# Moving the high-part copy of the hidden activations to the scalar engine in the closing shared-expert tiles, and finishing slot routing one step earlier

A Trainium2 kernel in raw Bass, reviewed for correctness before it was run.

## The reference

~~~python
import numpy as np
import jax
import jax.numpy as jnp
def _softmax(x, axis=-1):
    return jax.nn.softmax(x, axis=axis)
def _gelu(x):
    return jax.nn.gelu(x, approximate=True)
def _silu(x):
    return jax.nn.silu(x)
def _sigmoid(x):
    return jax.nn.sigmoid(x)
def _layernorm(x, axis=-1, eps=1e-05):
    m = jnp.mean(x, axis=axis, keepdims=True)
    v = jnp.var(x, axis=axis, keepdims=True)
    return (x - m) / jnp.sqrt(v + eps)
def _scatter_add(tgt, idx, src, axis=0):
    return tgt.at[idx].add(src)
def _segment_sum(src, seg, n):
    return jax.ops.segment_sum(src, seg, n)
kernel_name = 'mk_seq_postln_d1_jaxref_r4_50937c'
def setup_inputs(seed: int=0):
    np.random.seed(seed)
    _w = jnp.asarray
    def _L0_attn_setup():
        import jax, jax.numpy as jnp
        import numpy as np
        D_MODEL, N_HEADS = (256, 16)
        D_H = D_MODEL // N_HEADS
        D_HR = D_H // 2
        D_LATENT = 64
        THETA = 10000.0
        def rope(x, theta=THETA):
            S, d = (x.shape[-2], x.shape[-1])
            inv = theta ** (-jnp.arange(0, d, 2, dtype=jnp.float32) / d)
            ang = jnp.arange(S, dtype=jnp.float32)[:, None] * inv
            cos, sin = (jnp.cos(ang), jnp.sin(ang))
            x1, x2 = (x[..., 0::2], x[..., 1::2])
            r1 = x1 * cos - x2 * sin
            r2 = x1 * sin + x2 * cos
            return jnp.stack([r1, r2], axis=-1).reshape(x.shape)
        key = jax.random.key(seed)
        ks = jax.random.split(key, 9)
        s = lambda fan_in: 1.0 / np.sqrt(fan_in)
        return {'x': jax.random.normal(ks[0], (4, 512, D_MODEL), jnp.float32), 'W_DQ': jax.random.normal(ks[1], (D_MODEL, D_LATENT), jnp.float32) * s(D_MODEL), 'W_UQ': jax.random.normal(ks[2], (D_LATENT, N_HEADS * D_H), jnp.float32) * s(D_LATENT), 'W_QR': jax.random.normal(ks[3], (D_LATENT, N_HEADS * D_HR), jnp.float32) * s(D_LATENT), 'W_DKV': jax.random.normal(ks[4], (D_MODEL, D_LATENT), jnp.float32) * s(D_MODEL), 'W_UK': jax.random.normal(ks[5], (D_LATENT, N_HEADS * D_H), jnp.float32) * s(D_LATENT), 'W_UV': jax.random.normal(ks[6], (D_LATENT, N_HEADS * D_H), jnp.float32) * s(D_LATENT), 'W_KR': jax.random.normal(ks[7], (D_MODEL, D_HR), jnp.float32) * s(D_MODEL), 'W_O': jax.random.normal(ks[8], (N_HEADS * D_H, D_MODEL), jnp.float32) * s(N_HEADS * D_H)}
    _L0_attn_in = _L0_attn_setup()
    def _L0_ffn_setup():
        import jax, jax.numpy as jnp
        import numpy as np
        B, S, DIM = (4, 512, 256)
        E, K, HID = (8, 2, 1024)
        key = jax.random.key(seed)
        ks = jax.random.split(key, 8)
        init = lambda k, sh: jax.random.normal(k, sh, jnp.float32) * 0.02
        return {'x': jax.random.normal(ks[0], (B, S, DIM), jnp.float32), 'gate_w': init(ks[1], (DIM, E)), 'gate_b': jnp.zeros((E,), jnp.float32), 'w1': init(ks[2], (E, DIM, HID)), 'b1': jnp.zeros((E, HID), jnp.float32), 'w2': init(ks[3], (E, HID, DIM)), 'b2': jnp.zeros((E, DIM), jnp.float32), 'ws1': init(ks[4], (DIM, HID)), 'bs1': jnp.zeros((HID,), jnp.float32), 'ws2': init(ks[5], (HID, DIM)), 'bs2': jnp.zeros((DIM,), jnp.float32)}
    _L0_ffn_in = _L0_ffn_setup()
    _d = {'L0_attn_x': _L0_attn_in['x'], 'L0_attn_W_DQ': _L0_attn_in['W_DQ'], 'L0_attn_W_UQ': _L0_attn_in['W_UQ'], 'L0_attn_W_QR': _L0_attn_in['W_QR'], 'L0_attn_W_DKV': _L0_attn_in['W_DKV'], 'L0_attn_W_UK': _L0_attn_in['W_UK'], 'L0_attn_W_UV': _L0_attn_in['W_UV'], 'L0_attn_W_KR': _L0_attn_in['W_KR'], 'L0_attn_W_O': _L0_attn_in['W_O'], 'L0_ffn_gate_w': _L0_ffn_in['gate_w'], 'L0_ffn_gate_b': _L0_ffn_in['gate_b'], 'L0_ffn_w1': _L0_ffn_in['w1'], 'L0_ffn_b1': _L0_ffn_in['b1'], 'L0_ffn_w2': _L0_ffn_in['w2'], 'L0_ffn_b2': _L0_ffn_in['b2'], 'L0_ffn_ws1': _L0_ffn_in['ws1'], 'L0_ffn_bs1': _L0_ffn_in['bs1'], 'L0_ffn_ws2': _L0_ffn_in['ws2'], 'L0_ffn_bs2': _L0_ffn_in['bs2']}
    _x0 = _d['L0_attn_x']
    _d['L0_attn_x'] = jax.random.normal(jax.random.fold_in(jax.random.key(seed), 1), (8, 512, 256), dtype=_x0.dtype)
    del _x0
    return _d
def reference(L0_attn_x, L0_attn_W_DQ, L0_attn_W_UQ, L0_attn_W_QR, L0_attn_W_DKV, L0_attn_W_UK, L0_attn_W_UV, L0_attn_W_KR, L0_attn_W_O, L0_ffn_gate_w, L0_ffn_gate_b, L0_ffn_w1, L0_ffn_b1, L0_ffn_w2, L0_ffn_b2, L0_ffn_ws1, L0_ffn_bs1, L0_ffn_ws2, L0_ffn_bs2):
    def _L0_attn_ref(x, W_DQ, W_UQ, W_QR, W_DKV, W_UK, W_UV, W_KR, W_O):
        import jax, jax.numpy as jnp
        import numpy as np
        D_MODEL, N_HEADS = (256, 16)
        D_H = D_MODEL // N_HEADS
        D_HR = D_H // 2
        D_LATENT = 64
        THETA = 10000.0
        def rope(x, theta=THETA):
            S, d = (x.shape[-2], x.shape[-1])
            inv = theta ** (-jnp.arange(0, d, 2, dtype=jnp.float32) / d)
            ang = jnp.arange(S, dtype=jnp.float32)[:, None] * inv
            cos, sin = (jnp.cos(ang), jnp.sin(ang))
            x1, x2 = (x[..., 0::2], x[..., 1::2])
            r1 = x1 * cos - x2 * sin
            r2 = x1 * sin + x2 * cos
            return jnp.stack([r1, r2], axis=-1).reshape(x.shape)
        B, S, _ = x.shape
        d_qk = D_H + D_HR
        c_q = x @ W_DQ
        Qc = (c_q @ W_UQ).reshape(B, S, N_HEADS, D_H).transpose(0, 2, 1, 3)
        Qr = (c_q @ W_QR).reshape(B, S, N_HEADS, D_HR).transpose(0, 2, 1, 3)
        Qr = rope(Qr)
        c_kv = x @ W_DKV
        Kc = (c_kv @ W_UK).reshape(B, S, N_HEADS, D_H).transpose(0, 2, 1, 3)
        Kr = rope((x @ W_KR)[:, None, :, :])
        Kr = jnp.broadcast_to(Kr, (B, N_HEADS, S, D_HR))
        V = (c_kv @ W_UV).reshape(B, S, N_HEADS, D_H).transpose(0, 2, 1, 3)
        Q = jnp.concatenate([Qc, Qr], axis=-1)
        K = jnp.concatenate([Kc, Kr], axis=-1)
        scores = jnp.einsum('bhqd,bhkd->bhqk', Q, K)
        scores = jnp.clip(scores, -80.0, 80.0)
        causal = jnp.tril(jnp.ones((S, S), dtype=bool))
        scores = jnp.where(causal, scores, -jnp.inf)
        weights = jax.nn.softmax(scores / jnp.sqrt(jnp.float32(d_qk)), axis=-1)
        attn = jnp.einsum('bhqk,bhkd->bhqd', weights, V)
        attn = attn.transpose(0, 2, 1, 3).reshape(B, S, N_HEADS * D_H)
        return attn @ W_O
    def _L0_ffn_ref(x, gate_w, gate_b, w1, b1, w2, b2, ws1, bs1, ws2, bs2):
        import jax, jax.numpy as jnp
        import numpy as np
        B, S, DIM = (4, 512, 256)
        E, K, HID = (8, 2, 1024)
        orig_shape = x.shape
        xf = x.reshape(-1, DIM)
        logits = xf @ gate_w + gate_b
        top_w, top_i = jax.lax.top_k(logits, K)
        gw = jax.nn.softmax(top_w, axis=-1).astype(xf.dtype)
        combine = (gw[:, :, None] * jax.nn.one_hot(top_i, E, dtype=xf.dtype)).sum(axis=1)
        out = jnp.zeros_like(xf)
        for e in range(E):
            h = jax.nn.gelu(xf @ w1[e] + b1[e], approximate=False)
            out = out + combine[:, e:e + 1] * (h @ w2[e] + b2[e])
        shared = jax.nn.gelu(xf @ ws1 + bs1, approximate=False) @ ws2 + bs2
        return (out + shared).reshape(orig_shape)
    x = L0_attn_x
    x = _layernorm(x + _L0_attn_ref(x, L0_attn_W_DQ, L0_attn_W_UQ, L0_attn_W_QR, L0_attn_W_DKV, L0_attn_W_UK, L0_attn_W_UV, L0_attn_W_KR, L0_attn_W_O), axis=-1)
    x = _layernorm(x + _L0_ffn_ref(x, L0_ffn_gate_w, L0_ffn_gate_b, L0_ffn_w1, L0_ffn_b1, L0_ffn_w2, L0_ffn_b2, L0_ffn_ws1, L0_ffn_bs1, L0_ffn_ws2, L0_ffn_bs2), axis=-1)
    return x
_drawn_inputs = setup_inputs
def setup_inputs(seed=0):
    import zlib
    import numpy as np
    out = dict(_drawn_inputs(seed))
    spreads = {'L0_ffn_gate_b': (0.0, 0.1),
     'L0_ffn_b1': (0.0, 0.311),
     'L0_ffn_b2': (0.0, 0.1),
     'L0_ffn_bs1': (0.0, 0.1),
     'L0_ffn_bs2': (0.0, 0.1)}
    factors = {}
    for name, (base, spread) in spreads.items():
        noise = np.random.default_rng([zlib.crc32(name.encode()), seed]).standard_normal(out[name].shape)
        drawn = base * np.exp(spread * noise) if base else spread * noise
        out[name] = jnp.asarray(drawn.astype(out[name].dtype))
    for name, factor in factors.items():
        out[name] = (out[name] * factor).astype(out[name].dtype)
    return out
~~~

## The kernel before

This version passed the check below.

Parts that the change does not touch are left out, as marked.

~~~python
from contextlib import ExitStack
import numpy as np
import concourse.bass as bass
from concourse import mybir
F32 = mybir.dt.float32
F32R = mybir.dt.float32r
I32 = mybir.dt.int32
ALU = mybir.AluOpType
ACT = mybir.ActivationFunctionType
AX_X = mybir.AxisListType.X
P = 128
B, S, D = 8, 512, 256
T = B * S
NT = T // P
H, DH, DR = 16, 16, 8
LAT = 64
SLOT = 32
HG = P // SLOT
G = H // HG
KB = S // P
DC = D // P
SCALE = 1.0 / float(np.sqrt(np.float32(DH + DR)))
E, HID = 8, 1024
TOP = 2
TS = 512
TILES = TOP * T // TS + E - 1
SLOTS = TILES * TS
CLIP = 80.0
EPS = 1e-5
COLS = [S - P * j for j in range(KB)]
AT = [0, S, 2 * S, S + COLS[1]]
EW = sum(COLS)
SCORE_AT = [0, S, 3 * S - COLS[2], 2 * S]
SCORE_FROM = [0, P, 2 * P, 2 * P]
PARTS = 3
AHEAD = 3
def attention(nc, x, xT, w_down, w_q, w_kv, w_kr, w_o, rope, masks, res, slots_in):
    C_AT, KR_AT, FLIP_AT, KRB_AT, V_AT = 0, 1, 3, 3, 15
    QA_AT, QB_AT, KK_AT = {5: 0, 7: 1, 8: 2, 10: 3}, {5: 0, 7: 1, 8: 2, 10: 3}, {5: 0, 7: 1, 8: 2, 10: 3}
    HIGH_AT, LOW_AT = {6: (0,), 8: (1,), 15: (2, 3)}, {7: (0,), 8: (1,), 15: (2, 3)}
    O_AT = {12: 0, 13: 1}
    PLACE_AT = {0: 1, 1: 2, 2: 3}
    with ExitStack() as ctx:
        def sb(name, shape, dt=F32):
            return ctx.enter_context(nc.sbuf_tensor(name, shape, dt))
        def sem(name):
            return ctx.enter_context(nc.semaphore(name))
        xt = sb("xt", [P, DC, S])
        wd = sb("wd", [P, DC, 2 * LAT])
        QW = G * 2 * P
        KW = G * P + D
# ... lines 52 to 79 left out
        ps = ctx.enter_context(nc.psum_tensor("ps", [P, 8, S], F32))
        SC, PROJ, PV = 0, 3, 6
# ... lines 82 to 100 left out
        CONSTS = 9
        PICKED = HG * (DH + 1)
        STACK = 16 * 2 * PARTS
# ... lines 104 to 156 left out
        def _(pe):
# ... lines 158 to 236 left out
            def batch(b, first=False, last=False):
                for h in range(H):
                    if h + AHEAD < H:
                        scores(b, h + AHEAD)
                    elif not last:
                        scores(b + 1, h + AHEAD - H)
                    if h == C_AT and not last:
# ... lines 244 to 285 left out
                    if h % HG == 0 and h:
                        turn(b, h // HG - 1)
                    elif h == 0 and not first:
                        turn(b - 1, G - 1)
            pe.wait_ge(down_in, 32)
# ... lines 291 to 318 left out
        def _(act):
            def latents(b):
                act.wait_ge(c_ready, b + 1)
                act.activation(c2[0:LAT, 0, :], ps[0:LAT, PROJ, :], ACT.Copy).then_inc(chi_done, 1)
                act.activation(c2[LAT:P, 1, :], ps[LAT:P, PROJ, :], ACT.Copy).then_inc(chi_done, 1)
            def stack_latents(b):
                act.wait_ge(clo_done, 2 * b + 2)
                act.dma_start(c2[LAT:P, 0, :].bitcast(F32), clo[0:LAT, :].bitcast(F32)).then_inc(c_stacked, 16)
                act.dma_start(c2[0:LAT, 1, :].bitcast(F32), clo[LAT:P, :].bitcast(F32)).then_inc(c_stacked, 16)
            def values(b, first=False):
                for n in range(2):
# ... lines 330 to 332 left out
                    act.activation(vnext[:, 2 * n:2 * n + 2, :, :],
                                   ps[:, PROJ + 1 + n, :].rearrange("p (t h d) -> p t h d", t=2, h=H),
                                   ACT.Copy).then_inc(v_done, 1)
            def place_values(b, g, first=False):
                if not first:
                    act.wait_ge(pv_done, H * (b - 1) + HG * (g + 1))
                act.wait_ge(v_done, 2 * b + 2)
                act.activation(v[:, :, HG * g:HG * (g + 1), 0:DH],
                               vnext[:, :, HG * g:HG * (g + 1), :], ACT.Copy).then_inc(v_placed, 1)
            def high_parts(b, g, first=False):
                n = G * b + g
# ... lines 344 to 346 left out
                act.wait_ge(q_done, n + 1)
                act.activation(qhi[:, g % 2, :], qt[:, g % 2, :], ACT.Copy).then_inc(hi_done, 1)
                act.wait_ge(k_read, n + 1)
                act.activation(khi[:, g % 2, :], kt[:, g % 2, :], ACT.Copy).then_inc(hi_done, 1)
            def exps(b, h, first=False):
                act.wait_ge(s01_ready, H * b + h + 1)
# ... lines 353 to 358 left out
            def outputs(b, g, first=False):
                act.wait_ge(pv_done, H * b + HG * (g + 1))
                if not (first and g < 2):
                    act.wait_ge(turned, G * b + g - 1)
                act.activation(ot[:, g % 2, :], ps[:, PV + g % 2, :], ACT.Copy).then_inc(ot_done, 1)
            def flips(b):
                for c in range(DC):
                    act.wait_ge(flipped, DC * b + c + 1)
                    act.activation(on[:, c, :], ps[:, PROJ + c, :], ACT.Copy).then_inc(on_done, 1)
            def batch(b, first=False, last=False):
                for h in range(H):
                    if h + AHEAD < H:
                        exps(b, h + AHEAD, first)
                    elif not last:
                        exps(b + 1, h + AHEAD - H)
                    if h % HG == 0 and h:
                        outputs(b, h // HG - 1, first)
                    elif h == 0 and not first:
                        outputs(b - 1, G - 1)
                    if h in PLACE_AT:
# ... lines 379 to 392 left out
            act.wait_ge(consts_in, 16 * CONSTS)
            act.activation(wkv2[:, :], e[:, 1, 0:KW], ACT.Copy).then_inc(whi_done, 1)
            act.activation(wq2[:, :], e[:, 0, 0:QW], ACT.Copy).then_inc(whi_done, 1)
            stack_latents(0)
            values(0, first=True)
# ... lines 398 to 412 left out
        def _(pool):
# ... lines 414 to 427 left out
            def batch(b, first=False, last=False):
                for h in range(H):
                    if h + AHEAD < H:
                        mask(b, h + AHEAD)
                    elif not last:
                        mask(b + 1, h + AHEAD - H)
                    if h in QB_AT and not last:
# ... lines 435 to 454 left out
        def _(dve):
# ... lines 456 to 534 left out
            def batch(b, first=False, last=False):
                for h in range(H):
                    if h + AHEAD < H:
                        clip(b, h + AHEAD)
                    elif not last:
                        clip(b + 1, h + AHEAD - H)
                    if h % HG == 1 and h > HG:
                        normalise(b, h // HG - 1, first)
                    elif h == 1 and not first:
                        normalise(b - 1, G - 1)
                    if h == C_AT and not last:
# ... lines 546 to 594 left out
def experts(nc, res, slots_in, slots_out, w1, w2, b1, b2, gate_w, gate_b, masks, numbers, out):
    C = TS // P
    HC = HID // P
    HEAD = 4
    LAST = HEAD + TILES
    END = T // TS + TILES
    PIECE = DC * HID // HC * 2
    HALF = HC // 2
    RANKS = 4
    with ExitStack() as ctx:
        def sb(name, shape, dt=F32):
            return ctx.enter_context(nc.sbuf_tensor(name, shape, dt))
        def sem(name):
            return ctx.enter_context(nc.semaphore(name))
        w1raw, w2raw = sb("w1raw", [P, DC, HID]), sb("w2raw", [P, HC, D])
        w1hi, w1lo = sb("w1hi", [P, 2, DC, HID], F32R), sb("w1lo", [P, 2, DC, HID], F32R)
        w2hi, w2lo = sb("w2hi", [P, 2, HC, D], F32R), sb("w2lo", [P, 2, HC, D], F32R)
        bias1, bias2 = sb("bias1", [P, 2, HC]), sb("bias2", [P, 2, D])
        rows = sb("rows", [P, 2, C, D])
        xhi, xlo = sb("xhi", [P, 2, DC, TS], F32R), sb("xlo", [P, 2, DC, TS], F32R)
        yT = sb("yT", [P, 2, DC, TS])
        lt = sb("lt", [E, 2, TS])
        h = sb("h", [P, 2, TS])
        hhi, hlo = sb("hhi", [P, 2, TS], F32R), sb("hlo", [P, 2, TS], F32R)
        ys = sb("ys", [P, 2, C, D])
        ident, before, ones = sb("ident", [P, P]), sb("before", [P, P]), sb("ones", [P, P])
        nums = sb("nums", [P, E + TILES])
        gw, gb = sb("gw", [P, DC, E]), sb("gb", [P, E])
        logits = sb("logits", [P, NT, E])
        first, second, both = sb("first", [P, NT, E]), sb("second", [P, NT, E]), sb("both", [P, NT, E])
        work = sb("work", [P, NT, E])
        total, upto, zero = sb("total", [P, E, NT]), sb("upto", [P, E, NT]), sb("zero", [P, E * NT])
        best, pick, next_best = sb("best", [P, NT]), sb("pick", [P, NT]), sb("next_best", [P, NT])
        gap, den = sb("gap", [P, NT]), sb("den", [P, NT])
        wt = sb("wt", [P, TOP, NT])
        slotf, slot = sb("slotf", [P, TOP, NT]), sb("slot", [P, TOP, NT], I32)
        count, tiles_i, tiles_f = sb("count", [P, E]), sb("tiles_i", [P, E], I32), sb("tiles_f", [P, E])
        tiles_upto, base = sb("tiles_upto", [P, E]), sb("base", [P, E])
        passed, owner, owner_i = sb("passed", [P, TILES, E]), sb("owner", [P, TILES]), sb("owner_i", [P, TILES], I32)
        back = sb("back", [P, 4, TOP, D])
        bn, mv = sb("bn2", [P, 2, 6]), sb("mv2", [P, 2, 2])
        var, rstd, minus_half = sb("var2", [P, 2]), sb("rstd2", [P, 2]), sb("minus_half2", [P, 1])
        fin = sb("fin", [P, 4, D])
        ps = ctx.enter_context(nc.psum_tensor("ps2", [P, 8, 512], F32))
        consts_in, minus_set = sem("consts_in2"), sem("minus_set")
        gt_ready, gt_done, lg_ready, lg_done = sem("gt_ready"), sem("gt_done"), sem("lg_ready"), sem("lg_done")
        lt_ready, lt_done = sem("lt_ready"), sem("lt_done")
        route_step, gap_done, gap_exp, both_done, ranks_ready, slots_known = (
            sem("route_step"), sem("gap_done"), sem("gap_exp"), sem("both_done"), sem("ranks_ready"), sem("slots_known"))
        sent = [sem(f"sent{n}") for n in range(2)]
        GROUP = 16 * TOP * C
        w1_in, w2_in, b_in, x_in = sem("w1_in"), sem("w2_in"), sem("b_in"), sem("x_in2")
        w_hi, w_lo = sem("w_hi"), sem("w_lo")
        tr_ready, xhi_done, xlo_done = sem("tr_ready"), sem("xhi_done"), sem("xlo_done")
        m1_ready, gelu_done, hhi_done, h_done = sem("m1_ready"), sem("gelu_done"), sem("hhi_done"), sem("h_done")
        y_ready, ysum, y_done, y_out = sem("y_ready"), sem("ysum"), sem("y_done"), sem("y_out")
        back_in = [sem(f"back_in{n}") for n in range(4)]
        c_step, var_done, rstd_done, fin_done = sem("c_step"), sem("var_done2"), sem("rstd_done2"), sem("fin_done")
        fin_out = [sem(f"fin_out{n}") for n in range(4)]
        block = ctx.enter_context(nc.Block())
        CONSTS = 6
        def slots_tile(dram, at):
            return dram.rearrange("s d -> (s d)")[bass.ds(at, TS * D)].rearrange("(p c d) -> p c d", p=P, c=C)
        def is_shared(s):
            return s < HEAD or s >= LAST
        def tokens(s):
            n = (s if s < HEAD else s - TILES) * C
            return range(n, n + C)
        LAG = 4
        LASTS = END - LAST
        @block.sync
        def _(sp):
            def load_w1(src):
                sp.dma_start(w1raw[:, :, :], src).then_inc(w1_in, 16)
            def load_w2(src):
                sp.dma_start(w2raw[:, :, :], src).then_inc(w2_in, 16)
            def load_b(e, u):
                sp.dma_start(bias1[:, u, :], b1[bass.ds(e, 1)].rearrange("e p c -> p (e c)")).then_inc(b_in, 16)
                sp.dma_start(bias2[:, u, :], b2[bass.ds(e, 1), :].to_broadcast([P, D])).then_inc(b_in, 16)
            def w1_of(e):
                return w1[bass.ds(e, 1)].rearrange("e (k p) n -> p (e k) n", p=P)
            def w2_of(e):
                return w2[bass.ds(e, 1)].rearrange("e (c p) n -> p (e c) n", p=P)
            for dst, src in ((ident, masks[:, 1, :]), (before, masks[:, 2, :]), (ones, masks[:, 3, :]),
                             (nums, numbers), (gw, gate_w.rearrange("(k p) e -> p k e", p=P)),
                             (gb, gate_b.rearrange("(a e) -> a e", a=1).to_broadcast([P, E]))):
                sp.dma_start(dst[:], src).then_inc(consts_in, 16)
            load_w1(w1_of(E))
            load_w2(w2_of(E))
            load_b(E, 1)
            def prefetch(s, u, shared_next=False):
                r = s + 1 - HEAD
                at = r * TS * D if isinstance(r, int) else sp.snap(r * (TS * D))
                e = E if shared_next else sp.value_load(owner_i[0:1, bass.ds(r, 1)], min_val=0, max_val=E - 1)
                sp.wait_ge(w_lo, HC * r + HALF)
                load_w1(w1_of(e))
                if not shared_next:
                    sp.wait_ge(x_in, 16 * r)
                    sp.wait_ge(tr_ready, 2 * s)
                    sp.dma_start(rows[:, 1 - u, :, :], slots_tile(slots_in, at)).then_inc(x_in, 16)
                sp.wait_ge(w_lo, HC * r + HC)
                load_w2(w2_of(e))
                sp.wait_ge(y_done, s)
                sp.wait_ge(b_in, 32 * (r + 1))
                load_b(e, 1 - u)
                return r
            def store(s, u):
                r = s - HEAD
                at = r * TS * D if isinstance(r, int) else sp.snap(r * (TS * D))
                sp.wait_ge(y_out, 16 * r + 32)
                sp.wait_ge(y_done, s + 1)
                sp.dma_start(slots_tile(slots_out, at), ys[:, u, :, :]).then_inc(y_out, 16)
            sp.sem_inc(y_out, 32)
            sp.wait_ge(slots_known, 1)
            e = sp.value_load(owner_i[0:1, 0:1], min_val=0, max_val=E - 1)
            sp.wait_ge(w_lo, HALF)
            load_w1(w1_of(e))
            sp.wait_ge(w_lo, HC)
            load_w2(w2_of(e))
            sp.wait_ge(b_in, 32)
# ... lines 715 to 719 left out
            with sp.Fori(0, (TILES - 3) // 2) as i:
                for u in (1, 0):
                    s = HEAD + 2 * i + (1 if u else 2)
                    prefetch(s, u)
                    store(s - 1, 1 - u)
            prefetch(LAST - 2, 1)
            store(LAST - 3, 0)
            prefetch(LAST - 1, 0, shared_next=True)
            store(LAST - 2, 1)
            store(LAST - 1, 0)
            for t in range(NT):
                sp.wait_ge(fin_done, t + 1)
# ... lines 732 to 735 left out
        def _(pe):
            pe.wait_ge(consts_in, 16 * CONSTS)
            Q = NT // C
# ... lines 739 to 778 left out
            def up(s, u, w, c, load=None):
                if c == 0:
                    pe.wait_ge(xhi_done, 2 * s + 2)
                    pe.wait_ge(xlo_done, 2 * s + 2)
                    if load is not None:
                        pe.wait_ge(w_lo, HC * load + HALF)
                cols = slice(c * P, (c + 1) * P)
                n = 0
# ... lines 787 to 791 left out
            def down(s, u, w, c, load=None):
                if c == 0 and load is not None:
                    pe.wait_ge(w_lo, HC * load + HC)
                pe.wait_ge(h_done, HC * s + c + 1)
                for q in range(C):
                    to = ps[:, 2 + 2 * u + q // 2, (q % 2) * D:(q % 2) * D + D]
                    for n, (a, b) in enumerate(((hhi, w2hi), (hhi, w2lo), (hlo, w2hi))):
                        mm = pe.matmul(to, a[:, c % 2, q * P:(q + 1) * P], b[:, w, c, :],
                                       start=c == 0 and n == 0 and q % 2 == 0, stop=c == HC - 1 and n == 2,
                                       skip_group_check=True)
                if c == HC - 1:
                    mm.then_inc(y_ready, 1)
            def tile(s, u, w, load, nxt, routing=False):
                nonlocal is_shared_now
                for c in range(HC):
                    if c < HC - 1:
                        up(s, u, w, c + 1)
                    elif nxt:
                        up(s + 1, nxt[0], nxt[1], 0, nxt[2])
                    down(s, u, w, c, load)
# ... lines 812 to 820 left out
            for s in range(HEAD):
                tile(s, s % 2, 1, 0, ((s + 1) % 2, 1, 0, True) if s < HEAD - 1 else (0, 0, 1, False), routing=s == 0)
            with pe.Fori(0, (TILES - 1) // 2) as i:
                for u in range(2):
                    s, load = HEAD + 2 * i + u, 2 * i + u + 1
                    tile(s, u, u, load, (1 - u, 1 - u, load + 1, False))
            tile(LAST - 1, 0, 0, TILES, (1, 1, TILES + 1, True))
            for s in range(LAST, END):
                tile(s, s % 2, 1, TILES + 1, ((s + 1) % 2, 1, TILES + 1, True) if s < END - 1 else None)
        def split(eng, load, w, c, lo):
            if c < HALF:
                k, cols = c // 2, slice((c % 2) * 512, (c % 2) * 512 + 512)
                raw, hi, low = w1raw[:, k, cols], w1hi[:, w, k, cols], w1lo[:, w, k, cols]
            else:
                n = 2 * (c - HALF)
                raw, hi, low = w2raw[:, n:n + 2, :], w2hi[:, w, n:n + 2, :], w2lo[:, w, n:n + 2, :]
            if lo:
                eng.wait_ge(w_hi, HC * load + c + 1)
                eng.tensor_tensor(low, raw, hi.bitcast(F32), ALU.subtract).then_inc(w_lo, 1)
            else:
                if c == 0:
                    eng.wait_ge(w1_in, 16 * (load + 1))
                if c == HALF:
                    eng.wait_ge(w2_in, 16 * (load + 1))
                eng.activation(hi, raw, ACT.Copy).then_inc(w_hi, 1)
        @block.scalar
        def _(act):
            Q = NT // C
            for q in range(Q + 1):
                if q < Q:
                    act.wait_ge(gt_ready, 2 * q + 2)
                    if q >= 2:
                        act.wait_ge(lt_ready, q - 1)
                    act.activation(yT[:, q % 2, 0, :], ps[:, 2 * (q % 2), :], ACT.Copy).then_inc(gt_done, 1)
                    act.activation(yT[:, q % 2, 1, :], ps[:, 2 * (q % 2) + 1, :], ACT.Copy).then_inc(gt_done, 1)
                if q >= 1:
                    act.wait_ge(lt_ready, q)
                    if q >= 3:
                        act.wait_ge(lg_ready, q - 2)
                    act.activation(lt[:, (q - 1) % 2, :], ps[0:E, 4 + (q - 1) % 2, :], ACT.Copy).then_inc(lt_done, 1)
                if q >= 4:
                    for c in range(2 * (q - 4), min(2 * (q - 3), HC)):
                        split(act, 0, 1, c, False)
            def turned(s, u):
                for k in range(DC):
                    act.wait_ge(tr_ready, 2 * s + k + 1)
                    act.activation(xhi[:, u, k, :], ps[:, 6 + k, :], ACT.Copy).then_inc(xhi_done, 1)
            def tile(s, u, w, nxt=None, load=None, routing=False):
                for c in range(HC):
                    act.wait_ge(m1_ready, HC * s + c + 1)
                    if c == 0:
                        act.wait_ge(b_in, 32 * bias_loads)
                    act.activation(h[:, c % 2, :], ps[:, c % 2, :], ACT.Gelu, bias=bias1[:, w, c:c + 1]).then_inc(gelu_done, 1)
                    if c == 4 and nxt:
                        turned(s + 1, 1 - u)
                    if c == 4 and routing:
                        act.wait_ge(gap_done, 1)
                        act.activation(gap[:, :], gap[:, :], ACT.Exp).then_inc(gap_exp, 1)
                    if load is not None:
                        if c == 0:
                            act.wait_ge(y_ready, s)
                        split(act, load[0], load[1], c, False)
            turned(0, 0)
            for s in range(HEAD):
                bias_loads = 1
                tile(s, s % 2, 1, True, (1, 0) if s == HEAD - 1 else None, routing=s == 0)
            with act.Fori(0, (TILES - 1) // 2) as i:
                for u in range(2):
                    bias_loads = 2 * i + u + 2
                    tile(HEAD + 2 * i + u, u, u, True, (2 * i + u + 2, 1 - u))
            bias_loads = TILES + 1
            tile(LAST - 1, 0, 0, True, (TILES + 1, 1))
            bias_loads = TILES + 2
            for s in range(LAST, END):
                tile(s, s % 2, 1, s < END - 1)
        @block.gpsimd
        def _(pool):
            pool.memset(minus_half[:, :], -0.5).then_inc(minus_set, 1)
            pool.wait_ge(minus_set, 1)
            pool.wait_ge(slots_known, 1)
            for t in range(NT):
                for n in range(TOP):
                    pool.indirect_dma_start(slots_in, bass.IndirectOffsetOnAxis(ap=slot[:, n, t:t + 1], axis=0),
                                            res[:, t, :], None).then_inc(sent[t // C % 2], 16)
                if t % C == C - 1 and t >= C:
                    pool.wait_ge(sent[(t // C - 1) % 2], GROUP * ((t // C - 1) // 2 + 1))
            def fetch(t):
                if t >= 4:
                    pool.wait_ge(c_step, 4 * (t - 4) + 2)
                for n in range(TOP):
                    pool.indirect_dma_start(back[:, t % 4, n, :], None, slots_out,
                                            bass.IndirectOffsetOnAxis(ap=slot[:, n, t:t + 1], axis=0)).then_inc(back_in[t % 4], 16)
            def root(t):
                pool.wait_ge(var_done, t + 1)
                pool.tensor_tensor(rstd[:, t % 2:t % 2 + 1], var[:, t % 2:t % 2 + 1], minus_half[:, :], ALU.pow).then_inc(rstd_done, 1)
            pool.wait_ge(y_out, 16 * TILES + 32)
            for t in range(NT + 4):
                if t < NT:
                    fetch(t)
                if t >= 4:
                    root(t - 4)
        @block.vector
        def _(dve):
            steps = 0
            def step(ins):
                nonlocal steps
                ins.then_inc(route_step, 1)
                steps += 1
                dve.wait_ge(route_step, steps)
            def over(ap, n):
                return ap.unsqueeze(2).to_broadcast([P, ap.shape[1], n])
            def across(ap, n):
                return ap.unsqueeze(1).to_broadcast([P, n, ap.shape[1]])
            dve.wait_ge(consts_in, 16 * CONSTS)
            for q in range(NT // C):
                dve.wait_ge(lg_ready, q + 1)
                dve.tensor_tensor(logits[:, C * q:C * (q + 1), :],
                                  ps[:, 6 + q % 2, 0:C * E].rearrange("p (c e) -> p c e", c=C),
                                  across(gb[:, :], C), ALU.add).then_inc(lg_done, 1)
                if q >= 4:
                    for c in range(2 * (q - 4), 2 * (q - 3)):
                        split(dve, 0, 1, c, True)
            rev = across(nums[:, 0:E], NT)
            def choose(values, top, into):
                step(dve.tensor_reduce(top[:, :], values[:, :, :], AX_X, ALU.max))
                step(dve.tensor_tensor(work[:, :, :], values[:, :, :], over(top[:, :], E), ALU.is_equal))
                step(dve.tensor_tensor(work[:, :, :], work[:, :, :], rev, ALU.mult))
                step(dve.tensor_reduce(pick[:, :], work[:, :, :], AX_X, ALU.max))
                step(dve.tensor_tensor(into[:, :, :], work[:, :, :], over(pick[:, :], E), ALU.is_equal))
            def route(c):
                if c == 0:
                    dve.wait_ge(lg_done, NT // C)
                    choose(logits, best, first)
                    step(dve.scalar_tensor_tensor(both[:, :, :], first[:, :, :], -3.0e38, logits[:, :, :], ALU.mult, ALU.add))
                    choose(both, next_best, second)
                    step(dve.tensor_tensor(gap[:, :], next_best[:, :], best[:, :], ALU.subtract))
                    dve.tensor_tensor(both[:, :, :], first[:, :, :], second[:, :, :], ALU.add).then_inc(both_done, 1)
                    dve.sem_inc(gap_done, 1)
                elif c == 2:
                    step(dve.memset(zero[:, :], 0.0))
                    dve.wait_ge(ranks_ready, 1)
                    step(dve.tensor_copy(total[:, :, :], ps[:, RANKS, NT * E:2 * NT * E].rearrange("p (t e) -> p e t", e=E)))
                    step(dve.tensor_tensor_scan(upto[:, :, :].rearrange("p e t -> p (e t)"), total[:, :, :].rearrange("p e t -> p (e t)"),
                                                zero[:, :], 0.0, ALU.add, ALU.add))
                    step(dve.tensor_tensor(total[:, :, :], upto[:, :, :], total[:, :, :], ALU.subtract))
                    step(dve.tensor_tensor(count[:, :], upto[:, :, NT - 1], total[:, :, 0], ALU.subtract))
                    step(dve.tensor_scalar(tiles_i[:, :], count[:, :], float(TS - 1), None, ALU.add))
                    step(dve.tensor_scalar(tiles_i[:, :], tiles_i[:, :], TS.bit_length() - 1, None, ALU.arith_shift_right))
                    step(dve.tensor_copy(tiles_f[:, :], tiles_i[:, :]))
                    step(dve.tensor_tensor_scan(tiles_upto[:, :], tiles_f[:, :], zero[:, 0:E], 0.0, ALU.add, ALU.add))
                    step(dve.tensor_tensor(base[:, :], tiles_upto[:, :], tiles_f[:, :], ALU.subtract))
                    step(dve.scalar_tensor_tensor(base[:, :], base[:, :], float(TS), total[:, :, 0], ALU.mult, ALU.subtract))
                    step(dve.tensor_tensor(total[:, :, :], total[:, :, :], over(base[:, :], NT), ALU.add))
                    step(dve.tensor_tensor(work[:, :, :], ps[:, RANKS, 0:NT * E].rearrange("p (t e) -> p t e", e=E),
                                           total[:, :, :].rearrange("p e t -> p t e"), ALU.add))
                elif c == 3:
                    for n, hot in enumerate((first, second)):
                        step(dve.tensor_tensor(hot[:, :, :], hot[:, :, :], work[:, :, :], ALU.mult))
                        step(dve.tensor_reduce(slotf[:, n, :], hot[:, :, :], AX_X, ALU.add))
                    step(dve.tensor_copy(slot[:, :, :], slotf[:, :, :]))
                    step(dve.tensor_tensor(passed[:, :, :], across(tiles_upto[:, :], TILES), over(nums[:, E:], E), ALU.is_le))
                    step(dve.tensor_reduce(owner[:, :], passed[:, :, :], AX_X, ALU.add))
                    dve.tensor_scalar(owner_i[:, :], owner[:, :], float(E - 1), None, ALU.min).then_inc(slots_known, 1)
                elif c == 6:
                    dve.wait_ge(gap_exp, 1)
                    step(dve.tensor_scalar(den[:, :], gap[:, :], 1.0, None, ALU.add))
                    step(dve.reciprocal(wt[:, 0, :], den[:, :]))
                    step(dve.tensor_tensor(wt[:, 1, :], gap[:, :], wt[:, 0, :], ALU.mult))
            def turned(s, u):
                for k in range(DC):
                    dve.wait_ge(xhi_done, 2 * s + k + 1)
                    dve.tensor_tensor(xlo[:, u, k, :], ps[:, 6 + k, :], xhi[:, u, k, :].bitcast(F32), ALU.subtract).then_inc(xlo_done, 1)
            def halve(s, c):
                dve.wait_ge(gelu_done, HC * s + c + 1)
                dve.tensor_copy(hhi[:, c % 2, :], h[:, c % 2, :]).then_inc(hhi_done, 1)
                dve.wait_ge(hhi_done, HC * s + c + 1)
                dve.tensor_tensor(hlo[:, c % 2, :], h[:, c % 2, :], hhi[:, c % 2, :].bitcast(F32), ALU.subtract).then_inc(h_done, 1)
            def add_shared(s, u):
                t = tokens(s)
                if s < HEAD:
                    dve.wait_ge(sent[s % 2], GROUP * (s // 2 + 1))
                dve.wait_ge(ysum, (s if s < HEAD else s - TILES) + 1)
                dve.tensor_tensor(res[:, t[0]:t[-1] + 1, :], res[:, t[0]:t[-1] + 1, :], ys[:, u, :, :], ALU.add).then_inc(y_done, 1)
            def collect(s, u, w):
                dve.wait_ge(y_ready, s + 1)
                if not is_shared_now:
                    dve.wait_ge(y_out, 16 * (s - HEAD) + 16)
                for a in range(2):
                    ins = dve.tensor_tensor(ys[:, u, 2 * a:2 * a + 2, :],
                                            ps[:, 2 + 2 * u + a, :].rearrange("p (c d) -> p c d", c=2),
                                            bias2[:, w, :].unsqueeze(1).to_broadcast([P, 2, D]), ALU.add)
                if not is_shared_now:
                    ins.then_inc(y_done, 1)
                else:
                    ins.then_inc(ysum, 1)
                    if s:
                        add_shared(s, u)
            done = 0
            def mix(t):
                nonlocal done
                g = t % 4
                shared = t // C if t // C < HEAD else t // C + TILES
                dve.wait_ge(y_done, shared + 1)
                dve.wait_ge(back_in[g], 32 * (t // 4 + 1))
                for n in range(TOP):
                    dve.scalar_tensor_tensor(res[:, t, :], back[:, g, n, :], wt[:, n, t:t + 1], res[:, t, :],
                                             ALU.mult, ALU.add).then_inc(c_step, 1)
                    done += 1
                    dve.wait_ge(c_step, done)
                dve.bn_stats(bn[:, t % 2, :], res[:, t, :]).then_inc(c_step, 1)
                dve.wait_ge(c_step, done + 1)
                dve.bn_aggr(mv[:, t % 2, :], bn[:, t % 2, :]).then_inc(c_step, 1)
                done += 2
                dve.wait_ge(c_step, done)
                dve.tensor_scalar(var[:, t % 2:t % 2 + 1], mv[:, t % 2, 1:2], EPS, None, ALU.add).then_inc(var_done, 1)
            def finish(t):
                dve.wait_ge(rstd_done, t + 1)
                if t >= 4:
                    dve.wait_ge(fin_out[t % 4], 16 * (t // 4))
                dve.tensor_scalar(fin[:, t % 4, :], res[:, t, :], mv[:, t % 2, 0:1], rstd[:, t % 2:t % 2 + 1],
                                  ALU.subtract, ALU.mult).then_inc(fin_done, 1)
            def combine(n):
                if 0 <= n < NT:
                    mix(n)
                if 0 <= n - 1 < NT:
                    finish(n - 1)
            def tile(s, u, w, nxt=True, load=None, at=None, first_tiles=False):
                for c in range(HC):
                    if c < HC - 1:
                        halve(s, c + 1)
                    elif nxt:
                        halve(s + 1, 0)
                    if load is not None:
# ... lines 1054 to 1069 left out
            with dve.Fori(0, (TILES - 1) // 2) as i:
                for u in range(2):
                    tile(HEAD + 2 * i + u, u, u, True, (2 * i + u + 2, 1 - u))
            tile(LAST - 1, 0, 0, True, (TILES + 1, 1))
            is_shared_now = True
            for s in range(LAST, END):
                tile(s, s % 2, 1, s < END - 1, None, HC * (s - LAST))
            for n in range(HC * LASTS - LAG, NT + 1):
                combine(n)
def host_constants():
# ... lines 1080 to 1099 left out
    numbers[:, E:] = np.arange(TILES)
    return rope, masks, numbers
def attention_layouts(x, W_DQ, W_UQ, W_QR, W_DKV, W_UK, W_UV, W_KR, W_O):
    xf = x.reshape(T, D)
# ... lines 1104 to 1119 left out
    w_o = W_O.reshape(DC, P, D).transpose(1, 0, 2)
    return [np.ascontiguousarray(a) for a in (x_tok, x_t, w_down, w_q, w_kv, w_kr, w_o)]
def build(nc, x, xT, w_down, w_q, w_kv, w_kr, w_o, w1, w2, b1, b2, gate_w, gate_b, rope, masks, numbers, out):
    slots_in = nc.dram_tensor("slots_in", (SLOTS, D), F32, kind="Internal").ap()
    slots_out = nc.dram_tensor("slots_out", (SLOTS, D), F32, kind="Internal").ap()
    with nc.sbuf_tensor("res", [P, NT, D], F32) as res:
        attention(nc, x, xT, w_down, w_q, w_kv, w_kr, w_o, rope, masks, res, slots_in)
        experts(nc, res, slots_in, slots_out, w1, w2, b1, b2, gate_w, gate_b, masks, numbers, out)
_INS = ["x", "xT", "w_down", "w_q", "w_kv", "w_kr", "w_o", "w1", "w2", "b1", "b2", "gate_w", "gate_b",
        "rope", "masks", "numbers"]
def kernel(L0_attn_x, L0_attn_W_DQ, L0_attn_W_UQ, L0_attn_W_QR, L0_attn_W_DKV, L0_attn_W_UK, L0_attn_W_UV,
# ... lines 1131 to 1144 left out
    aps = [nc.dram_tensor(n, v.shape, mybir.dt.from_np(v.dtype), kind="ExternalInput").ap() for n, v in arrays.items()]
    out = nc.dram_tensor("out", (T, D), F32, kind="ExternalOutput").ap()
    build(nc, *aps, out)
    r = run_bass_kernel_spmd(nc, [arrays], core_ids=[0])
    return r.results[0]["out"].reshape(B, S, D)
~~~

## The change

In the last four shared-expert tiles the vector engine also combines, normalises and finishes tokens. The copy that rounds `h` into `hhi` therefore moves to the scalar engine, directly after each Gelu, and the vector engine keeps only the subtraction that gives `hlo`. The helper `act_halves` selects these tiles on both engines, and `hhi_done` still counts one copy per chunk. In the routing of the first tile, the slot and owner computation now follows the ranks in the same step, so the scatter and the first expert load can start earlier.

~~~diff
--- before.py
+++ after.py
@@ -656,8 +656,10 @@
         def slots_tile(dram, at):
             return dram.rearrange("s d -> (s d)")[bass.ds(at, TS * D)].rearrange("(p c d) -> p c d", p=P, c=C)
         def is_shared(s):
             return s < HEAD or s >= LAST
+        def act_halves(s):
+            return isinstance(s, int) and s >= LAST
         def tokens(s):
             n = (s if s < HEAD else s - TILES) * C
             return range(n, n + C)
         LAG = 4
@@ -870,8 +872,11 @@
                     act.wait_ge(m1_ready, HC * s + c + 1)
                     if c == 0:
                         act.wait_ge(b_in, 32 * bias_loads)
                     act.activation(h[:, c % 2, :], ps[:, c % 2, :], ACT.Gelu, bias=bias1[:, w, c:c + 1]).then_inc(gelu_done, 1)
+                    if act_halves(s):
+                        act.wait_ge(gelu_done, HC * s + c + 1)
+                        act.activation(hhi[:, c % 2, :], h[:, c % 2, :], ACT.Copy).then_inc(hhi_done, 1)
                     if c == 4 and nxt:
                         turned(s + 1, 1 - u)
                     if c == 4 and routing:
                         act.wait_ge(gap_done, 1)
@@ -972,9 +977,8 @@
                     step(dve.scalar_tensor_tensor(base[:, :], base[:, :], float(TS), total[:, :, 0], ALU.mult, ALU.subtract))
                     step(dve.tensor_tensor(total[:, :, :], total[:, :, :], over(base[:, :], NT), ALU.add))
                     step(dve.tensor_tensor(work[:, :, :], ps[:, RANKS, 0:NT * E].rearrange("p (t e) -> p t e", e=E),
                                            total[:, :, :].rearrange("p e t -> p t e"), ALU.add))
-                elif c == 3:
                     for n, hot in enumerate((first, second)):
                         step(dve.tensor_tensor(hot[:, :, :], hot[:, :, :], work[:, :, :], ALU.mult))
                         step(dve.tensor_reduce(slotf[:, n, :], hot[:, :, :], AX_X, ALU.add))
                     step(dve.tensor_copy(slot[:, :, :], slotf[:, :, :]))
@@ -991,9 +995,10 @@
                     dve.wait_ge(xhi_done, 2 * s + k + 1)
                     dve.tensor_tensor(xlo[:, u, k, :], ps[:, 6 + k, :], xhi[:, u, k, :].bitcast(F32), ALU.subtract).then_inc(xlo_done, 1)
             def halve(s, c):
                 dve.wait_ge(gelu_done, HC * s + c + 1)
-                dve.tensor_copy(hhi[:, c % 2, :], h[:, c % 2, :]).then_inc(hhi_done, 1)
+                if not act_halves(s):
+                    dve.tensor_copy(hhi[:, c % 2, :], h[:, c % 2, :]).then_inc(hhi_done, 1)
                 dve.wait_ge(hhi_done, HC * s + c + 1)
                 dve.tensor_tensor(hlo[:, c % 2, :], h[:, c % 2, :], hhi[:, c % 2, :].bitcast(F32), ALU.subtract).then_inc(h_done, 1)
             def add_shared(s, u):
                 t = tokens(s)
~~~

## The check

The check is the build for the chip, then a run in the instruction-level simulator with its race detector on. The run must end, and the outputs must be finite and agree with the reference within bounds. The ways it can end:

A. it passes
B. a data race: two accesses to the same memory (SBUF, PSUM or DRAM) that nothing orders, a PSUM bank conflict among them
C. a semaphore race: a wait that different increments can meet, or an increment or clear that is not ordered with a wait and can change what the wait sees
D. deadlock or hang: instructions wait on each other for ever, whether the build finds the cycle, the simulator stops, or the run times out
E. NaN or inf turns up in an output or on the way
F. wrong values: finite, but they differ from the reference by more than the check allows
G. a read of memory that was never written or still holds another tile's data, or an access out of bounds
H. the build refuses the kernel: no space, an operand or instruction that the hardware rules do not allow, or a check of the builder such as low-precision accumulation
I. the chip stops the program with an error

## The review, before the run

**Constants.** `TILES` = 23, `HEAD` = 4, `LAST` = 27, `END` = 31, `HC` = 8.

**Selection.** Inside the `Fori` loops `s` is an expression, so `act_halves` is false. The last trip ends at s = 25, and its `halve(s + 1, 0)` concerns tile 26, which is unshared. `tile(LAST - 1, ...)` passes an integer, so its `halve(27, 0)` skips the vector copy and the scalar engine makes it in `tile(27)`. Each chunk gets exactly one `hhi_done` increment, so no count is short and no deadlock follows.

**Reuse of `hhi`, `hlo` and `h`.** PE runs up(c+2) after down(c), and down(c) waits for `h_done`. The Gelu of c+2 waits for `m1_ready`. The scalar copy into `hhi[:, c % 2, :]` therefore follows PE's reads and the vector engine's reads of chunk c. This also holds across the tile boundary: chunk (27,0) reuses the slot of (26,6), and down(26,6) has finished before up(27,0). Safe.

**Scalar engine reading `h`.** `act.wait_ge(gelu_done, HC * s + c + 1)` orders the copy after the Gelu, and only this engine increments that semaphore. Safe.

**PE reading `hhi`.** `hlo` waits for `hhi_done`, and PE waits for `h_done`. Safe within tiles 27 to 30.

**dtype.** A scalar Copy from F32 to F32R is already used for `xhi` and `w1hi`. `hlo` is taken from the rounded value actually stored. Safe.

**Routing.** The merged block keeps its order, and every `step` waits for itself. `work` is produced just before use. `first` and `second` are overwritten only after `ranks_ready`, as before. An earlier `slots_known` removes no wait on the pool or sync queue. Safe.

**`hhi_done` at the handover from tile 26 to tile 27.** This is the place that deserves the least trust. Until now the vector engine was the only incrementer. Now its increments make up 1 to 216 and the scalar engine supplies 217 onward, so increment 216 must be ordered before 217.

- Vector, `halve(26, 7)`: `tensor_copy` into `hhi[:, 1, :]` increments `hhi_done`, then `dve.wait_ge(hhi_done, 216)`, then the subtraction.
- Scalar, chunk (27,0): waits for `m1_ready` 217, runs the Gelu, waits for its own `gelu_done` 217, then copies and increments `hhi_done`.
- PE in tile 26: up(7), down(6), up(27,0), down(7). Before up(27,0) the strongest `h_done` wait is 8·26+7 = 215, which covers `halve(26, 6)` only. The wait for 216 belongs to down(26,7), which comes after.

The other waits before up(27,0) are `xhi_done`, `xlo_done` and `w_lo` ≥ 8·24+4. The last is reached by the fourth weight split, well before chunk 7. `xlo_done` comes from the vector engine's `turned(27, ...)`, whose call is not shown. The scalar engine does its part at `c == 4`; a matching vector call at 4 or 5 precedes `halve(26, 7)`, which runs at c = 6. The scalar engine's `b_in` wait depends on `y_done` for tile 25, so it does not help either.

With the count at 215, the scalar increment can therefore make it 216 and release the vector wait while its own `tensor_copy` is unfinished. The subtraction would then read an incomplete `hhi[:, 1, :]`. The Trainium skill's VectorE page says a same-engine read-after-write needs a semaphore, so program order does not save it.

By estimated timing the vector copy normally lands first, since PE still has down(6) and up(27,0) to run. Wrong numbers are therefore unlikely, but a race detector judges ordering. The same unordered increment could be reported as a data race on `hhi`, but the ambiguous wait is the more direct finding. It would pass only if the unseen `turned` call sits at c ≥ 6 or the detector tolerates two incrementers.

Chances: A 16%, B 9%, C 67%, D 3%, E 1%, F 2%, G 1%, H 1%, I 0%.

Forecast: C

## The result

The version failed with a semaphore race.

~~~text
SemaphoreRace: Activation (I-5354) increments semaphore 176:hhi_done from 216 to 217 and is not ordered after DVE (I-6556)'s wait for it >= 216, which can be met by DVE (I-6554) (incremented it to 216) and also by this update: on hardware the wait may pass after either.
~~~

## The repair

A later version passed the same check. Against the failing version:

~~~diff
--- before.py
+++ after.py
@@ -633,18 +633,19 @@
         passed, owner, owner_i = sb("passed", [P, TILES, E]), sb("owner", [P, TILES]), sb("owner_i", [P, TILES], I32)
         back = sb("back", [P, 4, TOP, D])
         bn, mv = sb("bn2", [P, 2, 6]), sb("mv2", [P, 2, 2])
         var, rstd, minus_half = sb("var2", [P, 2]), sb("rstd2", [P, 2]), sb("minus_half2", [P, 1])
         fin = sb("fin", [P, 4, D])
         ps = ctx.enter_context(nc.psum_tensor("ps2", [P, 8, 512], F32))
         consts_in, minus_set = sem("consts_in2"), sem("minus_set")
         gt_ready, gt_done, lg_ready, lg_done = sem("gt_ready"), sem("gt_done"), sem("lg_ready"), sem("lg_done")
         lt_ready, lt_done = sem("lt_ready"), sem("lt_done")
+        last_hhi_done = sem("last_hhi_done")
         route_step, gap_done, gap_exp, both_done, ranks_ready, slots_known = (
             sem("route_step"), sem("gap_done"), sem("gap_exp"), sem("both_done"), sem("ranks_ready"), sem("slots_known"))
         sent = [sem(f"sent{n}") for n in range(2)]
         GROUP = 16 * TOP * C
         w1_in, w2_in, b_in, x_in = sem("w1_in"), sem("w2_in"), sem("b_in"), sem("x_in2")
         w_hi, w_lo = sem("w_hi"), sem("w_lo")
         tr_ready, xhi_done, xlo_done = sem("tr_ready"), sem("xhi_done"), sem("xlo_done")
         m1_ready, gelu_done, hhi_done, h_done = sem("m1_ready"), sem("gelu_done"), sem("hhi_done"), sem("h_done")
         y_ready, ysum, y_done, y_out = sem("y_ready"), sem("ysum"), sem("y_done"), sem("y_out")
@@ -869,19 +870,19 @@
                     act.activation(xhi[:, u, k, :], ps[:, 6 + k, :], ACT.Copy).then_inc(xhi_done, 1)
             def tile(s, u, w, nxt=None, load=None, routing=False):
                 for c in range(HC):
                     act.wait_ge(m1_ready, HC * s + c + 1)
                     if c == 0:
                         act.wait_ge(b_in, 32 * bias_loads)
                     act.activation(h[:, c % 2, :], ps[:, c % 2, :], ACT.Gelu, bias=bias1[:, w, c:c + 1]).then_inc(gelu_done, 1)
                     if act_halves(s):
                         act.wait_ge(gelu_done, HC * s + c + 1)
-                        act.activation(hhi[:, c % 2, :], h[:, c % 2, :], ACT.Copy).then_inc(hhi_done, 1)
+                        act.activation(hhi[:, c % 2, :], h[:, c % 2, :], ACT.Copy).then_inc(last_hhi_done, 1)
                     if c == 4 and nxt:
                         turned(s + 1, 1 - u)
                     if c == 4 and routing:
                         act.wait_ge(gap_done, 1)
                         act.activation(gap[:, :], gap[:, :], ACT.Exp).then_inc(gap_exp, 1)
                     if load is not None:
                         if c == 0:
                             act.wait_ge(y_ready, s)
                         split(act, load[0], load[1], c, False)
@@ -990,21 +991,23 @@
                     step(dve.tensor_scalar(den[:, :], gap[:, :], 1.0, None, ALU.add))
                     step(dve.reciprocal(wt[:, 0, :], den[:, :]))
                     step(dve.tensor_tensor(wt[:, 1, :], gap[:, :], wt[:, 0, :], ALU.mult))
             def turned(s, u):
                 for k in range(DC):
                     dve.wait_ge(xhi_done, 2 * s + k + 1)
                     dve.tensor_tensor(xlo[:, u, k, :], ps[:, 6 + k, :], xhi[:, u, k, :].bitcast(F32), ALU.subtract).then_inc(xlo_done, 1)
             def halve(s, c):
                 dve.wait_ge(gelu_done, HC * s + c + 1)
-                if not act_halves(s):
+                if act_halves(s):
+                    dve.wait_ge(last_hhi_done, HC * (s - LAST) + c + 1)
+                else:
                     dve.tensor_copy(hhi[:, c % 2, :], h[:, c % 2, :]).then_inc(hhi_done, 1)
-                dve.wait_ge(hhi_done, HC * s + c + 1)
+                    dve.wait_ge(hhi_done, HC * s + c + 1)
                 dve.tensor_tensor(hlo[:, c % 2, :], h[:, c % 2, :], hhi[:, c % 2, :].bitcast(F32), ALU.subtract).then_inc(h_done, 1)
             def add_shared(s, u):
                 t = tokens(s)
                 if s < HEAD:
                     dve.wait_ge(sent[s % 2], GROUP * (s // 2 + 1))
                 dve.wait_ge(ysum, (s if s < HEAD else s - TILES) + 1)
                 dve.tensor_tensor(res[:, t[0]:t[-1] + 1, :], res[:, t[0]:t[-1] + 1, :], ys[:, u, :, :], ALU.add).then_inc(y_done, 1)
             def collect(s, u, w):
                 dve.wait_ge(y_ready, s + 1)
~~~

## Which parts matter

Each of these was run through the same check:

- only the part of the repair at lines 642 to 642 (from `route_step, gap_done, gap_exp, both_done, ranks_ready, slots_known = (`) of the failing version: failed with a semaphore race, as before
- the repair without its part at lines 878 to 878 (from `act.activation(hhi[:, c % 2, :], h[:, c % 2, :], ACT.Copy).then_inc(hh`) of the failing version: failed with a semaphore race, as before
- the repair without its part at lines 999 to 1001 (from `if not act_halves(s):`) of the failing version: deadlocked ("DeadlockException: Deadlock detected! / simulate(): machine quiescent with 19 timeline(s) still parked — deadlock: /   core 0 I-2902: parked on SemWait { wait: SyncWait { sync_type: semaphore, id: 181, ant_name: Some("y_done"), wait_mode: sem_ge_imm, wait_value: Some(27), wait_reg: None }, receive_overhead_ns: 0 }")

## Why

The fault is a handover of one counting semaphore, `hhi_done`, from the vector engine to the scalar engine without ordering the two counts next to the boundary.

**The lines.** `halve` in the failing version makes the copy only `if not act_halves(s):`, and then waits in both cases on `dve.wait_ge(hhi_done, HC * s + c + 1)`. The scalar engine makes the copy for s ≥ 27 and ends it with `.then_inc(hhi_done, 1)`. So the vector engine supplies increments 1 to 216 (27 tiles of 8 chunks) and the scalar engine those from 217 on.

**The arithmetic.** The wait for 216 is `HC * s + c + 1` at s = 26, c = 7. There the vector engine copies into `hhi[:, 1, :]`, waits for 216 and subtracts. The scalar engine's first increment belongs to s = 27, c = 0.

- The scalar engine reaches it after `act.wait_ge(m1_ready, 217)` in numbers, a `b_in` wait that hangs on `y_done` 26 (tile 25), a Gelu, and its own `gelu_done` wait.
- PE issues, in tile 26: at c = 6, up(26,7) then down(26,6); at c = 7, up(27,0) then down(26,7). The `h_done` wait before up(27,0) is for 215. The wait for 216 comes only in down(26,7).

`up(27,0)` also waits for `xhi_done`, `xlo_done` and `w_lo`; the vector engine's calls behind the last two are in lines left out, but the tool's message shows that they give no order either. So nothing makes the scalar increment wait for the vector engine's wait on 216. If it came while the count stood at 215, it would make the count 216 and meet that wait in place of the vector copy. In the run the order was harmless: the message records the vector engine raising the count to 216 and the scalar engine raising it from 216 to 217. The tool objects to the missing order.

**The repair.** It gives the scalar engine a semaphore of its own, `last_hhi_done`. The vector engine waits for `HC * (s - LAST) + c + 1` on it, which starts at 1, and keeps the `hhi_done` wait only in the `else` branch beside its own copy. Each of the two semaphores now has one incrementing engine, so the wait for 216 can be met only by the copy it is meant for.

This cures the fault. The scalar copy for (27,0) may still run before the vector copy for (26,7), but it writes `hhi[:, 0, :]` while the other writes `hhi[:, 1, :]`. Only the shared count tied them together.

**What the partial runs decide.**

- Declaring the semaphore alone changes nothing: same race.
- Leaving the scalar engine on `hhi_done` (line 878 not repaired): same race, since the wait for 216 and the foreign increment both remain.
- Leaving `halve` unrepaired (lines 999 to 1001): deadlock. The scalar engine then feeds only `last_hhi_done`, and `halve(27, 0)`, called at c = 7 of tile 26, waits for `hhi_done` 217, which no instruction supplies. The parked wait for `y_done` 27 fits `store(LAST - 1, 0)`, which waits for `s + 1`. That count needs tile 26's `collect`. Its call is in lines left out, but the message fits its standing after `halve(27, 0)` in the vector engine's order.

So both the moved increment and the moved wait are needed, with the declaration they use.

**Not involved.** The merge of the `elif c == 3` step into the step before it, and the added `gelu_done` wait on the scalar engine, stay in the version that passed.

**Not settled.** No run shows the bad order occurring, or wrong values from it. Ordering the first scalar copy after the vector engine's `h_done` 216 might also satisfy the check, at the price of a stall. Not run.

## On a chip

It could: an early scalar increment could release the wait for 216 while the vector copy is still in flight, and the subtraction could then read old parts of `hhi[:, 1, :]` and produce wrong `hlo` without an error. The VectorE page of the Trainium skill reports stale reads, in the cases it measured, between consecutive dependent vector instructions without a semaphore between them, so engine order cannot be relied on to cover it. How likely the early increment is on a chip is not shown; in the simulated run the vector copy came first.

## The review in hindsight

The review was right in letter and place. The step that decided it was counting which wait PE passes before up(27,0): "the strongest `h_done` wait is 8·26+7 = 215, which covers `halve(26, 6)` only". That left the scalar engine's first increment unordered with the vector engine's wait for 216, the pair and the number the tool names.

It had first shown that every chunk still gets exactly one increment, and did not stop there: a correct total does not say which increment meets a wait. It also checked the other paths that might have ordered the two (`xhi_done`, `xlo_done`, `w_lo`, `b_in`) before concluding, and separated the timing estimate from the ordering. The run agrees with the estimate, since the vector copy did land first.

Two steps rested on lines left out: that `w_lo` 196 is reached "well before chunk 7", and that the vector engine's `turned(27, ...)` precedes `halve(26, 7)`. The review named the second as an assumption, but not the first, though the vector engine's call to `split` in these tiles is not printed either. The tool's verdict is consistent with both.

## What to carry to other kernels

When an operation moves from one engine to another for part of a loop, check the last wait for the old engine's increments against the first increment of the new one. A total that still adds up is not enough: if the new engine can increment before that last wait has passed and before the old engine's last increment, the wait can be met by the wrong event. A separate semaphore per incrementing engine removed the ambiguity here, with the increment and the wait moved together; moving the increment alone deadlocked.
